# A change to a kernel

A Trainium2 kernel in raw Bass. Each change is traced through the code before it is run; then its result is given, and at the end why.

## The inputs

From the reference program:

~~~python
kernel_name = 'mk_conv_seq_d4_conv_nchw512_r2_ae8121'
~~~

The reference program's inputs, by name, type and shape:

~~~text
x: float32 [8, 256, 32, 32]
L0_conv_gn_scale: float32 [256]
L0_conv_gn_bias: float32 [256]
L0_conv_qkv_w: float32 [768, 256]
L0_conv_qkv_b: float32 [768]
L0_conv_proj_w: float32 [256, 256]
L0_conv_proj_b: float32 [256]
L1_conv_Wa: float32 [192, 256]
L1_conv_Wo: float32 [256, 128]
L1_conv_gamma: float32 [1]
L2_conv_gn_weight: float32 [256]
L2_conv_gn_bias: float32 [256]
L2_conv_qkv_weight: float32 [768, 256]
L2_conv_qkv_bias: float32 [768]
L2_conv_proj_weight: float32 [256, 256]
L2_conv_proj_bias: float32 [256]
L3_conv_gamma: float32 [256]
L3_conv_beta: float32 [256]
L3_conv_w_qkv: float32 [768, 256]
L3_conv_w_out: float32 [256, 256]
L3_conv_b_out: float32 [256]
~~~

## The kernel

This version passes the check below. Parts that the changes do not touch are left out, as marked.

~~~python
from contextlib import ExitStack
import concourse.bass as bass
from concourse import mybir
F32 = mybir.dt.float32
F32R = mybir.dt.float32r
BF16 = mybir.dt.bfloat16
ALU = mybir.AluOpType
ACT = mybir.ActivationFunctionType
AX_X = mybir.AxisListType.X
P = 128
B = 8
C = 256
N = 1024
T = C // P
HEADS = 8
DH = C // HEADS
HPT = P // DH
QW = 512
NQ = N // QW
KC = N // P
QT = QW // P
HC1 = 32
VC1 = C // 2
EPS = 1e-5
SCALE = float(DH) ** -0.5
SPLIT = 3 * DH
MAXROW = SPLIT
ROWS = MAXROW + 2 * HPT
SCORE_BANKS = 2
MAX_BANKS = 3
SIDE_BANKS = 2
PROB_SLOTS = 4
POOLED = 8
STEPS = {1: KC // HPT, 2: KC, 3: KC}
MAXIMA = {1: QT * NQ, 2: HPT * QT * NQ, 3: HPT * QT * NQ}
LAG = 2 * HPT
DIVIDE_EVERY = 2
AFTER_FINISH = 17
KEYS_BY = 29
LAST_PIECE = 30
START_MAX = 1
FIRST_MAX = 14
ROW_GAP = 2
ROW_SLOTS = 6
MOST_MAXIMA = 3
AHEAD = 3
BEHIND = 4
PIECE_AHEAD = 2
COLS = {name: T * i for i, name in enumerate(
# ... lines 50 to 52 left out
CONST_COLS = 3 * P + T
def normalise(layer):
    return ([("stats", layer, t, i) for t in range(T) for i in range(NQ)]
            + [("norm", layer), ("side", layer, "mean"), ("power", layer), ("affine", layer)]
            + [("apply", layer, t, i) for t in range(T) for i in range(NQ)])
def split_operand(layer, m):
    return [x for i in range(NQ) for x in (("side", layer, "qk", m, i), ("stack", layer, m, i))]
def side(layer, what, n):
    return [("side", layer, what, i) for i in range(n)]
def channel_attention(first):
    if first:
        return (normalise(0) + side(0, "rows", 2) + side(0, "turn", KC // 2))
    return ([("side", 0, "gram"), ("side", 0, "keys"), [("side", 0, "logits"), ("softmax0",)]]
            + [("side", 0, x) for x in ("attv", "attb", "projb", "mix")] + side(0, "out", T * NQ))
def before_layer1():
    return split_operand(1, 0) + side(1, "v", 2)
def after_layer1(rest=True):
    more = split_operand(2, 0) + split_operand(2, 1) + side(2, "v", KC // 2)
    return side(1, "out", T * NQ) + [("save",)] + normalise(2) + (more if rest else [])
def chunks(piece):
    if piece[0] != "side":
        return 1
    return {"qk": T, "v": T, "out": 1 if piece[1] == 1 else T, "gram": KC, "keys": T, "mix": T}.get(piece[2], 1)
def cut(pieces):
    return [x for piece in pieces for x in [("begin", c) + piece[1:] for c in range(chunks(piece) - 1)] + [piece]]
def spread(first, last, pieces):
    pieces = cut(pieces)
    return [(first + (last - first) * (2 * i + 1) // (2 * len(pieces)), x) for i, x in enumerate(pieces)]
def group_sequence():
    after = AFTER_FINISH
    end = LAST_PIECE
    slots = KC * HPT
    late2_qk = split_operand(2, 2) + split_operand(2, 3)
    out3 = side(3, "out", T * NQ) + [("store",)]
    late2 = [(2, 0, spread(0, after, late2_qk[:4]) + spread(after, end, late2_qk[4:] + out3))]
    late2_first = [(2, 0, spread(0, end, late2_qk))]
    def layer2(prior, following):
        q3 = split_operand(3, 0) + split_operand(3, 1) if prior else []
        a = [(0, ("load",))] if following else []
        if prior:
            a += zip((1, 2, 3, 4, 5, 8, 13, 15, 17, 18, 19, 20), normalise(3))
            early = [x for x in q3[:4] if x[0] == "side"]
            q3 = [x for x in q3 if x not in early]
            a += spread(22, end, early)
        a.append((21, ("reload",)))
        late = []
        if following:
            a += zip((10, 12, 14, 16, 17, 20, 26, 27), normalise(0))
            late = [*zip((0, 1, 2, 3), normalise(0)[-T * NQ:])]
        turned = (side(0, "rows", 2) + side(0, "turn", KC // 2)) if following else []
        v3 = side(3, "v", KC // 2) if prior else []
        c = channel_attention(False) if following else []
        more = spread(4, KEYS_BY, q3[2:4] + turned + c[:3] + q3[4:])
        return [(2, 1, a), (2, 2, [(0, x) for x in q3[:2]] + late + more), (2, 3, spread(0, end, c[3:] + v3))]
    out2 = side(2, "out", T * NQ)
    layer1 = [(1, 0, []), (1, 1, [])]
    q3 = split_operand(3, 2) + split_operand(3, 3)
    early3 = [x for x in q3[:4] if x[0] == "side"]
    out1 = after_layer1(False)
    def gap(pieces):
        return (None, None, pieces)
    first = ([gap([("load",)] + channel_attention(True) + channel_attention(False) + before_layer1())] + layer1
             + [gap(after_layer1())] + late2_first)
    second = layer2(False, True) + [gap(out2 + before_layer1())] + layer1 + [gap(after_layer1())] + late2_first
    steady = (layer2(True, True)
              + [(3, 0, spread(0, 12, before_layer1()) + spread(after, end, out2),
                  [(3, 1, 12, 0, 12), (1, 0, 8, 14, 21), (1, 0, None, 22, 22), (1, 1, 8, 23, 29)]),
                 (1, 0, [], [(1, 1, None, 2, 2), (3, 1, 10, 0, 7)]),
                 (1, 1, spread(0, 6, early3), [(3, 1, 10, 0, 4), (3, 1, None, 6, 6)]),
                 (3, 1, spread(0, 12, [x for x in q3 if x not in early3])
                  + spread(after, end, out1[:T * NQ + 1]),
                  [(3, 2, 32, FIRST_MAX, slots - 7), (3, 2, None, slots - 5, slots - 5)]),
                 (3, 2, [*zip((0, 1, 2, 3, 4, 9, 10, 15, 17, 18, 19, 20), out1[T * NQ + 1:])]
                  + spread(20, KEYS_BY, split_operand(2, 0) + split_operand(2, 1))),
                 (3, 3, spread(0, end, side(2, "v", KC // 2)))] + late2)
    rest3 = [(3, 1, []), (3, 2, []), (3, 3, []), gap(out3)]
    last2 = layer2(True, False) + [(3, 0, spread(0, after, q3[:4]) + spread(after, end, out2 + q3[4:]))] + rest3
    last3 = ([gap(normalise(3) + split_operand(3, 0) + split_operand(3, 1) + side(3, "v", KC // 2)),
              (3, 0, spread(0, end, q3))] + rest3)
    return [first, second, steady, last2, last3]
RUNS = [1, 1, B - 2, 1, 1]
STEADY = 2
def flat(pieces):
    return [x for piece in pieces for x in (piece if isinstance(piece, list) else [piece])]
class Load:
    HAND_OVER = 1.0
    def __init__(self):
        self.tensor = self.vector = self.scalar = 0.0
        self.exps, self.maxes = [0.0] * SCORE_BANKS, [0.0] * MAX_BANKS
    def product(self, length):
        self.tensor += length
        return self.tensor + self.HAND_OVER
    def on_scalar(self, ready, length):
        self.scalar = max(self.scalar, ready) + length
        return self.scalar
    def on_vector(self, ready, length):
        self.vector = max(self.vector, ready) + length
        return self.vector
    def room(self):
        return self.maxes[-MAX_BANKS] <= self.tensor
    def add(self, e):
        kind = e[0]
# ... lines 155 to 160 left out
        elif kind in ("value", "values"):
# ... lines 162 to 164 left out
        elif kind == "evacuate":
            self.on_scalar(self.tensor + self.HAND_OVER, 4.4)
        elif kind == "begin":
            self.product(4)
        elif kind == "side":
            what = e[2]
            ready = self.product({"mean": 0.2, "rows": 0.5, "turn": 2, "attb": 0.2, "projb": 0.2}.get(what, 4))
            if what in ("mean", "attb", "projb", "out"):
                self.on_vector(ready, 3 if what == "out" else 1)
            else:
                ready = self.on_scalar(ready, 2.4)
                if what == "qk":
                    self.on_vector(ready + self.HAND_OVER, 2.8)
        elif kind == "maxrow":
            self.on_scalar(self.product(0.4), 2.2)
        elif kind in ("stats", "divide", "split", "softmax0", "norm", "affine"):
            self.on_vector(self.tensor, {"stats": 2.8, "divide": 5, "split": 2, "softmax0": 6}.get(kind, 1.5))
        elif kind == "apply":
            self.on_scalar(self.tensor, 2.2)
def plans():
    out = []
    late = []
    divides = []
    load = Load()
    def close(plan, pieces):
        while [x[0] for x in plan if x[0] in ("begin", "side")][-1:] == ["begin"]:
            plan += flat([pieces.pop(0)[1]])
    def advance(plan, pieces=()):
        x = late.pop(0)
        if x[0] == "values" and x[3] == STEPS[x[1]] - 1:
            close(plan, pieces)
        plan.append(x)
        if x[0] == "values" and x[3] == STEPS[x[1]] - 1:
            plan += [("finish",) + x[1:3], ("evacuate",) + x[1:3]]
            divides.extend(("divide",) + x[1:3] + (i,) for i in range(QT))
    turns = group_sequence()
    for n, groups in enumerate(turns):
        plan = []
        sought = {}
        counted = [0]
        def room():
            for e in plan[counted[0]:]:
                load.add(e)
            counted[0] = len(plan)
            return load.room()
        def seek(layer, g, count):
            first = sought.get((layer, g), 0)
            sought[layer, g] = first + count
            return [("max", layer, g, a) for a in range(first, first + count)]
        def starved(piece, slot):
            room()
            return (piece[0] <= slot + PIECE_AHEAD and piece[1][0] in ("begin", "side", "stack")
                    and piece[1][-1] != "mean" and load.exps[-SCORE_BANKS] > load.tensor + 1)
        for at, (layer, g, pieces, *maxima) in enumerate(groups):
# ... lines 219 to 237 left out
            for slot in range(slots):
# ... lines 239 to 251 left out
                                             and (room() or done < due - BEHIND)):
                            plan += seek(to_layer, to_g, 1)
                            done, here = done + 1, here + 1
                        placed[to_layer, to_g] = done
                        if slot == high and sought[to_layer, to_g] == MAXIMA[to_layer]:
                            plan.append(("split", to_layer, to_g))
                if divides and slot % DIVIDE_EVERY == 0:
                    plan.append(divides.pop(0))
                while pieces and (pieces[0][0] <= slot or slot == slots - 1 or starved(pieces[0], slot)):
                    plan += flat([pieces.pop(0)[1]])
                while j == HPT - 1 and len(late) > LAG:
                    advance(plan, pieces)
        out.append(plan)
    assert not late and not divides
    return out
class Events:
    def __init__(self, all_plans, events_of, weight=lambda e: 1):
        self.rank, self.events, self.weight = [], [], weight
        for plan in all_plans:
# ... lines 271 to 280 left out
    def number(self, turn, e):
        return self.start[turn.n] + self.events[turn.n].index(e)
    def events_before(self, turn, here):
        return sum(turn.place[e] < turn.place[here] for e in self.events[turn.n])
    def slot(self, turn, e):
        assert self.total[STEADY] % PROB_SLOTS == 0
        return self.number(turn, e) % PROB_SLOTS
class Turn:
    def __init__(self, eng, all_plans, n, used=()):
        self.eng, self.n, self.plan = eng, n, all_plans[n]
        self.place = {}
        for i, e in enumerate(self.plan):
            self.place[e] = i
        self.base, self.used = {}, set()
        if n == STEADY:
            name = eng.engine.name
            self.values = [eng.alloc_register(f"awaited{i}_{name}") for i in range(2)]
            for i, events in enumerate(used):
                self.base[events] = eng.alloc_register(f"before{i}_{name}")
                eng.reg_mov(self.base[events], events.start[n] + events.ahead)
    def value(self, events, more):
        if self.n != STEADY:
            return events.start[self.n] + events.ahead + more
        self.used.add(events)
        assert events in self.base, events.events[self.n][:3]
        if more == 0:
            return self.base[events]
        self.values.reverse()
        self.eng.reg_add(self.values[0], self.base[events], more)
        return self.values[0]
    def before(self, events):
        return self.value(events, 0)
    def after(self, events, e, less=0):
        return self.value(events, events.rank[self.n][e] - less)
    def until(self, events, here):
        n = sum(events.weight(e) for e in events.events[self.n] if self.place[e] < self.place[here])
        return self.value(events, n)
    def last(self, events, any_of, here, at=None):
        ranks = [events.rank[self.n][e] for e in any_of
                 if e in events.rank[self.n] and self.place[at or e] < self.place[here]]
        if ranks:
            return self.value(events, max(ranks))
        prior = [self.n - 1] + ([self.n] if self.n == STEADY else [])
        back = [events.total[i] - events.rank[i][e] for i in prior for e in any_of
                if i >= 0 and e in events.rank[i]]
        return self.value(events, -min(back)) if back else None
    def steps_back(self, starts, start, n):
        i = starts.events[self.n].index(start) - n
        if i >= 0:
            return starts.events[self.n][i]
        prior = [self.n - 1] + ([self.n] if self.n == STEADY else [])
        found = {starts.events[k][i] for k in prior if k >= 0}
        assert len(found) <= 1
        return found.pop() if found else None
    def end(self):
        assert self.used == set(self.base), [x.events[self.n][:2] for x in set(self.base) - self.used]
        for events, register in self.base.items():
            self.eng.reg_add(register, register, events.total[self.n])
def build(nc, x, wqk0T, wv0, wp0T, rows0, waT1, woT1, wqkv2T, wp2T, wqkv3T, wp3T, cols, consts, scratch, out):
    PLANS = plans()
    def when(test, weight=lambda e: 1):
        return Events(PLANS, lambda e: [e] if test(e) else [], weight)
    LOADS_X = when(lambda e: e[0] == "load", lambda e: 16)
    SAVES = when(lambda e: e[0] == "save", lambda e: 16)
    RELOADS = when(lambda e: e[0] == "reload", lambda e: 16)
    STORES = when(lambda e: e[0] == "store", lambda e: 16)
    SIDE = when(lambda e: e[0] in ("side", "maxrow", "finish"))
    assert SIDE.total[STEADY] % SIDE_BANKS == 0
    def bank_of(n, e):
        return (SIDE.start[n] + SIDE.rank[n][e] - 1) % SIDE_BANKS
    class SideEvents(Events):
        def __init__(self, bank):
            by_turn = [[e for e in SIDE.events[n] if bank_of(n, e) == bank] for n in range(len(PLANS))]
            super().__init__(by_turn, lambda e: [e])
    SIDES = [SideEvents(bank) for bank in range(SIDE_BANKS)]
    MAXES = when(lambda e: e[0] == "max")
    SCORES = when(lambda e: e[0] == "score")
    VALUES = when(lambda e: e[0] == "values")
    GROUPS = when(lambda e: e[0] == "finish")
    SPLITS = when(lambda e: e[0] == "split")
    ROWS_PLACED = when(lambda e: e[0] == "maxrow", lambda e: 16)
    NORMS = when(lambda e: e[0] == "norm")
    SOFTMAX0 = when(lambda e: e[0] == "softmax0")
    PIECES = when(lambda e: e[0] == "side" and e[2] == "qk")
    STEP_STARTS = when(lambda e: e[0] == "score" and e[4] == 0)
    def adds(e):
        if e[0] != "values":
            return []
        _, layer, g, s = e
        tiles = range(HPT * s, HPT * (s + 1)) if layer == 1 else [s]
        return [("add", layer, g, a) for a in tiles if a and (layer == 1 or a < POOLED)]
    ADDS = Events(PLANS, adds)
    STACKED = [Events(PLANS, lambda e, s=s: [e] if e[0] == "stack" and e[-1] % 2 == s else [],
                      lambda e: 16 * (6 if e[1] == 1 else 3)) for s in range(2)]
    OWN = {"stats": 1, "norm": 2, "softmax0": 4, "split": 2, "divide": 1}
    def own_steps(e):
        if e[0] == "affine":
            return 6 if e[1] == 0 else 3
        if e[0] == "side":
            return 1 if e[2] == "mean" else 0
        return OWN.get(e[0], 0)
    VSTEPS = when(own_steps, own_steps)
    ctx = ExitStack()
    with ctx:
        def sb(name, shape, dt=F32):
            return ctx.enter_context(nc.sbuf_tensor(name, shape, dt))
        def sem(name):
            return ctx.enter_context(nc.semaphore(name))
# ... lines 389 to 408 left out
        att = sb("att", [P, T, N])
        att1 = att[:, 1, :]
# ... lines 411 to 413 left out
        stats = sb("stats", [P, T, NQ, 6])
# ... lines 415 to 431 left out
        attb = sb("attb", [P, T])
# ... lines 433 to 435 left out
        Q = sb("Q", [P, HEADS, N], F32R)
        K = sb("K", [P, HEADS, N], F32R)
# ... lines 438 to 440 left out
        negmax = sb("negmax", [P, QT * HPT])
        maxsplit = sb("maxsplit", [P, QT * HPT, 2], BF16)
        prob = [sb(f"prob{i}", [P, HPT, QW]) for i in range(PROB_SLOTS)]
        acc = sb("acc", [P, HPT, QW])
        max_rows = sb("max_rows", [P, QW], F32R)
        sums = sb("sums", [P, QW])
        psum = ctx.enter_context(nc.psum_tensor("psum", [P, 8, QW], F32))
        score_bank = [psum[:, i, :] for i in range(SCORE_BANKS)]
        max_bank = [psum[:, SCORE_BANKS + i, :] for i in range(MAX_BANKS)]
        values_bank = psum[:, 5, :]
        side_banks = [psum[:, 6 + i, :] for i in range(SIDE_BANKS)]
        loaded = sem("loaded")
        kones = sem("kones")
# ... lines 454 to 466 left out
        side_frees = [sem(f"side{i}_free") for i in range(SIDE_BANKS)]
# ... lines 468 to 481 left out
        evacuated = sem("evacuated")
        group_done = sem("group_done")
        turned = sem("turned")
        NEEDS = {("side", 0, "gram"): ("side", 0, "turn", KC // 2 - 1), ("side", 0, "keys"): ("side", 0, "gram"),
# ... lines 486 to 489 left out
        SEMAPHORES = [
            (x_loaded, LOADS_X), (saved, SAVES), (reloaded, RELOADS), (stored, STORES), (vstep, VSTEPS),
            (moments_ready, NORMS), (var_ready, NORMS), (rstd_ready, NORMS), (affine_ready, NORMS), (h_ready, NORMS),
            *zip(side_fulls, SIDES), *zip(side_frees, SIDES), (hi_ready, PIECES), (lo_ready, PIECES),
            (stacked[0], STACKED[0]), (stacked[1], STACKED[1]), (l0_ready, SOFTMAX0), (l0_exp, SOFTMAX0),
            (l0T_ready, SOFTMAX0), (max_full, MAXES), (max_free, MAXES), (maxsplit_ready, SPLITS),
            (rows_placed, ROWS_PLACED),
            (score_full, SCORES), (exp_done, SCORES), (prob_used, VALUES), (added, ADDS),
            (evacuated, GROUPS), (group_done, GROUPS)]
        def col(name, t=None):
            a = COLS[name]
            return cols_sb[:, a:a + T] if t is None else cols_sb[:, a + t:a + t + 1]
        def image(ap, b):
            return ap[b].rearrange("(t p) n -> p t n", p=P)
        LOADS = [(wqk0_sb, wqk0T), (wv0_sb, wv0), (wp_sb[0], wp0T), (wa1_sb, waT1), (wqkv_sb[2], wqkv2T),
                 (wp_sb[2], wp2T), (wqkv_sb[3], wqkv3T), (wp_sb[3], wp3T)]
        N_LOADS = len(LOADS) + 4
        def head_rows(j):
            return slice(DH * j, DH * (j + 1))
        def filled(b, e):
            bank = bank_of(b.n, e)
            return side_fulls[bank], b.after(SIDES[bank], e)
        def taken(b, e):
            bank = bank_of(b.n, e)
            return side_frees[bank], b.after(SIDES[bank], e)
        def run(eng, program, used):
            for n in range(len(PLANS)):
                b = Turn(eng, PLANS, n, used)
                if n == STEADY:
                    with eng.Fori(n - 1, n - 1 + RUNS[n]) as number:
                        program(b, number)
                        b.end()
                else:
                    program(b, sum(RUNS[:n]) - 1)
        @block.sync
        def _(sp):
            for semaphore, events in SEMAPHORES:
                if events.ahead:
                    sp.sem_inc(semaphore, events.ahead)
            for dst, src in LOADS:
                sp.dma_start(dst[:, :, :], src.rearrange("(t p) o -> p t o", p=P)).then_inc(loaded, 16)
            sp.dma_start(wo1_sb[:, :], woT1).then_inc(loaded, 16)
            sp.dma_start(rows0_sb[:, :], rows0).then_inc(loaded, 16)
# ... lines 533 to 589 left out
        def _(pool):
            pool.memset(K[MAXROW:ROWS, :, :].bitcast(F32), 0.0).then_inc(kones, 1)
            for j in range(HPT):
                for t in range(T):
                    pool.wait_ge(kones, 1 + 2 * (T * j + t))
                    pool.memset(K[MAXROW:MAXROW + 2 * j + 2, HPT * t + j, :].bitcast(F32), 1.0).then_inc(kones, 1)
                    pool.wait_ge(kones, 2 + 2 * (T * j + t))
                    pool.memset(K[MAXROW:MAXROW + max(2 * j, 1), HPT * t + j, :].bitcast(F32),
                                0.0 if j else 1.0).then_inc(kones, 1)
            pool.wait_ge(set_up, 4)
            def program(b, number):
                for e in b.plan:
                    if e[0] == "power":
                        pool.wait_ge(var_ready, b.after(NORMS, ("norm", e[1])))
                        pool.tensor_tensor(rstd[:, :], gvar[:, :], half_power[:, :], ALU.pow).then_inc(rstd_ready, 1)
                    elif e[0] == "values":
                        _, layer, g, s = e
                        slot, before = prob[VALUES.slot(b, e)], prob[VALUES.slot(b, e) - 1]
                        for add in adds(e):
                            a = add[3]
                            j = a % HPT if layer == 1 else HPT - 1
                            pool.wait_ge(exp_done, b.last(SCORES, [("score", layer, g, s, j)], e))
                            if layer == 1:
                                total, this, first = acc[:, 0, :], slot[:, j, :], slot[:, 0, :]
                            else:
                                total, this, first = acc[:, :, :], slot[:, :, :], before[:, :, :]
                            if a == 1:
                                pool.wait_ge(evacuated, b.until(GROUPS, e))
                            else:
                                pool.wait_ge(added, b.after(ADDS, add, 1))
                            pool.tensor_tensor(total, first if a == 1 else total, this, ALU.add).then_inc(added, 1)
            run(pool, program, [NORMS, SCORES, GROUPS, ADDS])
        @block.scalar
        def _(act):
            act.wait_ge(loaded, 16 * N_LOADS)
            act.activation(ident_bf[:, :], const_sb[:, IDENT:IDENT + P], ACT.Identity).then_inc(set_up, 1)
            def program(b, number):
                for e in b.plan:
# ... lines 628 to 643 left out
                    elif e[0] == "side":
# ... lines 645 to 667 left out
                        elif what == "v":
                            act.wait_ge(*filled(b, e))
                            i, per = e[3], KC // 2 if layer == 1 else 2
                            act.copy(vT[layer][:, per * i:per * (i + 1), :],
                                     side_bank.rearrange("p (a c) -> p a c", a=per)).then_inc(side_free, 1)
                    elif e[0] == "softmax0":
                        act.wait_ge(l0_ready, b.after(SOFTMAX0, e))
                        act.activation(l0[:, :, :], l0[:, :, :], ACT.Exp, scale=SCALE).then_inc(l0_exp, 1)
                    elif e[0] == "maxrow":
                        if ROWS_PLACED.start[b.n] + ROWS_PLACED.rank[b.n][e] > 16:
                            act.wait_ge(rows_placed, b.after(ROWS_PLACED, e, 16))
                        act.wait_ge(*filled(b, e))
                        n = 2 if e[1] == 1 else 2 * HPT
                        act.copy(max_rows[MAXROW:MAXROW + n, :], side_bank[MAXROW:MAXROW + n, :]).then_inc(side_free, 1)
                    elif e[0] == "evacuate":
                        _, layer, g = e
                        act.wait_ge(*filled(b, ("finish", layer, g)))
                        dst = att1 if layer == 1 else att[:, g // NQ, :]
                        act.copy(dst[:, (g % NQ) * QW:(g % NQ + 1) * QW], values_bank).then_inc(evacuated, 1)
                        before = GROUPS.rank[b.n][("finish", layer, g)] - 1
                        if GROUPS.start[b.n] + before:
                            act.wait_ge(group_done, b.value(GROUPS, before))
                        act.copy(sums[:, :], side_banks[bank_of(b.n, ("finish", layer, g))]).then_inc(
                            side_frees[bank_of(b.n, ("finish", layer, g))], 1)
                    elif e[0] == "score":
                        _, layer, g, s, j = e
                        start = ("score", layer, g, s, 0)
                        if j == 0:
                            lead = STEP_STARTS.start[b.n] - VALUES.start[b.n]
                            used = lead + STEP_STARTS.events[b.n].index(start) + 1 - PROB_SLOTS
                            if VALUES.start[b.n] + used > 0:
                                act.wait_ge(prob_used, b.value(VALUES, used))
                            old = b.steps_back(STEP_STARTS, start, PROB_SLOTS)
                            if old is not None:
                                _, old_layer, old_g, old_s, _ = old
                                a = HPT * old_s + HPT - 1 if old_layer == 1 else max(1, old_s)
                                if old_layer == 1 or old_s < POOLED:
                                    at = ("values", old_layer, old_g, old_s if old_layer == 1 else a)
                                    act.wait_ge(added, b.last(ADDS, [("add", old_layer, old_g, a)], e, at))
                        act.wait_ge(score_full, b.after(SCORES, e))
                        act.activation(prob[STEP_STARTS.slot(b, start)][:, j, :],
                                       score_bank[(SCORES.rank[b.n][e] - 1) % SCORE_BANKS], ACT.Exp,
                                       scale=1.0 if layer == 1 else SCALE).then_inc(exp_done, 1)
            run(act, program, [ROWS_PLACED, GROUPS, NORMS, STORES, *SIDES, *STACKED, SOFTMAX0, SCORES, VALUES, ADDS])
        @block.vector
        def _(dve):
            dve.wait_ge(loaded, 16 * N_LOADS)
            dve.memset(ones[:, :], 1.0).then_inc(set_up, 1)
            dve.memset(half_power[:, :], -0.5).then_inc(set_up, 1)
            dve.memset(count_n[:, :], float(N)).then_inc(set_up, 1)
            dve.wait_ge(biased, 1)
            dve.tensor_tensor(projb2[:, :], side_banks[0][:, 0:T], col("proj2_b"), ALU.add).then_inc(biased, 1)
            def program(b, number):
                for e in b.plan:
                    steps = [0]
                    if e in SIDE.rank[b.n]:
                        bank = bank_of(b.n, e)
                        side_bank, side_full, side_free = side_banks[bank], side_fulls[bank], side_frees[bank]
                    def own(ins):
                        steps[0] += 1
                        ins.then_inc(vstep, 1)
                        dve.wait_ge(vstep, b.after(VSTEPS, e, own_steps(e) - steps[0]))
                    if e[0] == "stats":
                        _, layer, t, i = e
# ... lines 732 to 757 left out
                    elif e[0] == "softmax0":
# ... lines 759 to 762 left out
                        dve.tensor_tensor(l0[:, :, :], logits, l0max[:, :].unsqueeze(2).broadcast_to([P, T, DH]),
                                          ALU.subtract).then_inc(l0_ready, 1)
                        dve.wait_ge(l0_ready, b.after(SOFTMAX0, e))
                        dve.sem_inc(side_frees[bank], 1)
                        dve.wait_ge(l0_exp, b.after(SOFTMAX0, e))
                        own(dve.tensor_reduce(l0sum[:, :], l0[:, :, :], AX_X, ALU.add))
                        own(dve.reciprocal(l0sum[:, :], l0sum[:, :]))
# ... lines 770 to 773 left out
                    elif e[0] == "side":
                        layer, what = e[1], e[2]
                        if what == "mean":
                            dve.wait_ge(*filled(b, e))
                            dve.tensor_copy(gm[:, :, :].rearrange("p t s -> p (t s)"),
                                            side_bank[:, 0:2 * T]).then_inc(side_free, 1)
                            dve.wait_ge(*taken(b, e))
                            own(dve.tensor_tensor(small[:, :], gm[:, :, 0], gm[:, :, 0], ALU.mult))
                            dve.scalar_tensor_tensor(gvar[:, :], gm[:, :, 1], EPS, small[:, :], ALU.add,
                                                     ALU.subtract).then_inc(var_ready, 1)
                        elif what == "attb":
                            dve.wait_ge(*filled(b, e))
                            dve.tensor_copy(attb[:, :], side_bank[:, 0:T]).then_inc(side_free, 1)
                        elif what == "projb":
                            dve.wait_ge(*filled(b, e))
                            dve.tensor_tensor(projb0[:, :], side_bank[:, 0:T], col("proj0_b"),
                                              ALU.add).then_inc(side_free, 1)
                        elif what == "qk":
                            dve.wait_ge(hi_ready, b.after(PIECES, e))
                            m, i = e[3], e[4]
                            if layer == 1:
                                dve.tensor_tensor(lo[i][0:2 * HC1, :], side_bank[0:2 * HC1, :],
                                                  hi[i][0:2 * HC1, :].bitcast(F32), ALU.subtract).then_inc(lo_ready, 1)
                            else:
                                bias = col(("bq2", "bk2")[m % 2], m // 2) if layer == 2 else 0.0
                                dve.scalar_tensor_tensor(lo[i][:, :], side_bank, bias, hi[i][:, :].bitcast(F32),
                                                         ALU.add, ALU.subtract).then_inc(lo_ready, 1)
                            dve.wait_ge(lo_ready, b.after(PIECES, e))
                            dve.sem_inc(side_free, 1)
                        elif what == "out":
# ... lines 804 to 823 left out
                            if i == T * NQ - 1:
                                dve.wait_ge(*taken(b, e))
                    elif e[0] == "max":
                        _, layer, g, a = e
                        dve.wait_ge(max_full, b.after(MAXES, e))
                        bank = max_bank[(MAXES.rank[b.n][e] - 1) % MAX_BANKS]
                        dve.tensor_reduce(maxpart[layer][:, a // NQ, a % NQ:a % NQ + 1], bank, AX_X,
                                          ALU.max).then_inc(max_free, 1)
                    elif e[0] == "split":
                        _, layer, g = e
                        n = MAXIMA[layer] // NQ
                        dve.wait_ge(max_free, b.after(MAXES, ("max", layer, g, MAXIMA[layer] - 1)))
                        own(dve.tensor_reduce(negmax[:, 0:n], maxpart[layer][:, 0:n, :], AX_X, ALU.max, negate=True))
                        if ROWS_PLACED.start[b.n] + ROWS_PLACED.rank[b.n][("maxrow", layer, g)] > 16:
                            dve.wait_ge(rows_placed, b.after(ROWS_PLACED, ("maxrow", layer, g), 16))
                        own(dve.tensor_copy(maxsplit[:, 0:n, 0], negmax[:, 0:n]))
                        dve.tensor_tensor(maxsplit[:, 0:n, 1], negmax[:, 0:n], maxsplit[:, 0:n, 0],
                                          ALU.subtract).then_inc(maxsplit_ready, 1)
                    elif e[0] == "divide":
                        _, layer, g, i = e
                        part = slice(i * P, (i + 1) * P)
                        dst = (att1 if layer == 1 else att[:, g // NQ, :])[:, (g % NQ) * QW:(g % NQ + 1) * QW]
                        if i == 0:
                            dve.wait_ge(evacuated, b.last(GROUPS, [("finish", layer, g)], e))
                            dve.wait_ge(*taken(b, ("finish", layer, g)))
                        own(dve.reciprocal(sums[:, part], sums[:, part]))
                        ins = dve.tensor_tensor(dst[:, part], dst[:, part], sums[:, part], ALU.mult)
                        if i == QT - 1:
                            ins.then_inc(group_done, 1)
                    assert steps[0] == own_steps(e), (e, steps)
            run(dve, program, [ROWS_PLACED, LOADS_X, VSTEPS, NORMS, *SIDES, SOFTMAX0, PIECES, RELOADS, MAXES, GROUPS])
        @block.tensor
        def _(pe):
            pe.wait_ge(loaded, 16 * N_LOADS)
            pe.wait_ge(set_up, 4)
            pe.wait_ge(kones, 1 + 2 * HEADS)
            for ot in range(T):
# ... lines 861 to 866 left out
            def program(b, number):
                for e in b.plan:
# ... lines 869 to 881 left out
                    if piece[0] == "side":
                        layer, what = piece[1], piece[2]
                        def share(parts):
                            parts = list(parts)
                            n = chunks(piece)
                            return parts[chunk * len(parts) // n:(chunk + 1) * len(parts) // n]
# ... lines 888 to 892 left out
                        elif what == "rows":
                            pe.wait_ge(h_ready, b.after(NORMS, ("norm", 0)))
                            if e[3] == 0:
                                for t in range(T):
# ... lines 897 to 904 left out
                        elif what == "turn":
                            for a in range(2):
                                for t in range(T):
                                    kt = 2 * piece[3] + a
                                    ins = pe.transpose(side_bank[:, a * C + t * P:a * C + (t + 1) * P],
                                                       ha[:, t, kt * P:(kt + 1) * P], ident)
                        elif what == "gram":
                            for t, kt in share((t, kt) for t in range(T) for kt in range(KC)):
                                ins = pe.matmul(side_bank[:, t * C:(t + 1) * C], hT[:, kt, t * P:(t + 1) * P],
                                                hT[:, kt, :], start=(kt == 0), stop=(kt == KC - 1))
                        elif what == "keys":
                            for it in share(range(T)):
                                dst = side_bank[:, it * C:(it + 1) * C]
# ... lines 918 to 980 left out
                                                    start=(t == 0), stop=(t == T - 1))
                        elif what == "out":
                            i = piece[3]
                            ot, part = i // NQ, slice((i % NQ) * QW, (i % NQ + 1) * QW)
                            if layer != 0 and i == 0 and chunk == 0:
                                g = NQ - 1 if layer == 1 else T * NQ - 1
                                pe.wait_ge(group_done, b.last(GROUPS, [("finish", layer, g)], e))
                            if layer == 1:
                                ins = pe.matmul(side_bank, wo1_sb[:, ot * P:(ot + 1) * P], att1[:, part],
                                                start=True, stop=True)
                            else:
                                w, src = (mixT, ha) if layer == 0 else (wp_sb[layer], att)
                                for t in share(range(T)):
# ... lines 994 to 997 left out
                    elif e[0] == "max":
                        _, layer, g, a = e
                        r = MAXES.rank[b.n][e]
                        if MAXES.start[b.n] + r > MAX_BANKS:
                            pe.wait_ge(max_free, b.after(MAXES, e, MAX_BANKS))
                        half = slice((a % NQ) * QW, (a % NQ + 1) * QW)
                        if a == 0 and (layer == 1 and g == 0 or layer != 1 and g % NQ == 0):
# ... lines 1005 to 1074 left out
                    elif e[0] == "finish":
                        _, layer, g = e
                        add = ("add", layer, g, (KC if layer == 1 else POOLED) - 1)
                        at = ("values", layer, g, STEPS[1] - 1 if layer == 1 else POOLED - 1)
                        pe.wait_ge(added, b.last(ADDS, [add], e, at))
                        for j in range(HPT):
                            ins = pe.matmul(side_bank[head_rows(j), :], ones[:, :], acc[:, 0 if layer == 1 else j, :],
                                            start=(layer == 1 or POOLED == KC), stop=True, tile_position=(0, DH * j))
                        ins.then_inc(side_full, 1)
            run(pe, program, [ROWS_PLACED, *SIDES, NORMS, SOFTMAX0, GROUPS, MAXES, *STACKED, SPLITS, SCORES, ADDS])
def kernel(**inputs):
    import numpy as np
    import concourse.bacc as bacc
    from concourse.bass_utils import run_bass_kernel_spmd
    a = {k: np.asarray(v) for k, v in inputs.items()}
    def column(v):
        return v.reshape(T, P).T
    def beside(v):
        return v.reshape(T, HPT, DH, -1).transpose(0, 2, 1, 3).reshape(v.shape)
    def qkv(w):
        return np.concatenate([beside(w[:C]), beside(w[C:2 * C]), w[2 * C:]]).T
    cols = [a["L0_conv_gn_scale"], a["L0_conv_gn_bias"], a["L0_conv_qkv_b"][2 * C:], a["L0_conv_proj_b"],
            a["L2_conv_gn_weight"], a["L2_conv_gn_bias"], beside(a["L2_conv_qkv_bias"][:C]),
            beside(a["L2_conv_qkv_bias"][C:2 * C]), a["L2_conv_qkv_bias"][2 * C:], a["L2_conv_proj_bias"],
            a["L3_conv_gamma"], a["L3_conv_beta"], a["L3_conv_b_out"], np.broadcast_to(a["L1_conv_gamma"], (C,))]
    consts = np.zeros((P, CONST_COLS), np.float32)
    for i in range(P):
        consts[i, IDENT + i] = 1.0
        for at, width in ((MEAN8, C // 32), (MEAN32, C // 8)):
            consts[i, at + i // width * width:at + (i // width + 1) * width] = 1.0 / width
    arrays = {
        "x": a["x"].reshape(B, C, N),
        "wqk0T": a["L0_conv_qkv_w"][:2 * C].T, "wv0": a["L0_conv_qkv_w"][2 * C:], "wp0T": a["L0_conv_proj_w"].T,
        "rows0": a["L0_conv_qkv_b"][:2 * C].reshape(1, 2 * C),
        "waT1": a["L1_conv_Wa"].T, "woT1": a["L1_conv_Wo"].T,
        "wqkv2T": qkv(a["L2_conv_qkv_weight"]), "wp2T": a["L2_conv_proj_weight"].T,
        "wqkv3T": qkv(a["L3_conv_w_qkv"]), "wp3T": a["L3_conv_w_out"].T,
        "cols": np.concatenate([column(v) for v in cols], axis=1), "consts": consts,
    }
    arrays = {k: np.ascontiguousarray(v) for k, v in arrays.items()}
    nc = bacc.Bacc("TRN2", target_bir_lowering=False, num_devices=1)
    args = {k: nc.dram_tensor(f"in_{k}", v.shape, F32, kind="ExternalInput").ap() for k, v in arrays.items()}
    scratch = nc.dram_tensor("scratch", (B, C, N), F32, kind="Internal").ap()
    out = nc.dram_tensor("out_0", (B, C, N), F32, kind="ExternalOutput").ap()
    build(nc, **args, scratch=scratch, out=out)
    r = run_bass_kernel_spmd(nc, [{f"in_{k}": v for k, v in arrays.items()}], core_ids=[0])
    return r.results[0]["out_0"].reshape(B, C, 32, 32)
~~~

## The check

Each version is built for the chip and then run in the instruction-level simulator with its race detector on. The run must end, and the outputs must be finite and agree with the reference within bounds. A version can fail by a data race, a semaphore race, a deadlock, NaN or inf, wrong values, a read of memory that it has not written, or a refusal by the build. The simulator fills memory that was never written with NaN and refuses most reads of bytes that still belong to an earlier tile.

## Change 1, to the kernel above

~~~diff
--- before.py
+++ after.py
@@ -34,7 +34,6 @@
 STEPS = {1: KC // HPT, 2: KC, 3: KC}
 MAXIMA = {1: QT * NQ, 2: HPT * QT * NQ, 3: HPT * QT * NQ}
 LAG = 2 * HPT
-DIVIDE_EVERY = 2
 AFTER_FINISH = 17
 KEYS_BY = 29
 LAST_PIECE = 30
@@ -168,17 +167,18 @@
             self.product(4)
         elif kind == "side":
             what = e[2]
-            ready = self.product({"mean": 0.2, "rows": 0.5, "turn": 2, "attb": 0.2, "projb": 0.2}.get(what, 4))
-            if what in ("mean", "attb", "projb", "out"):
-                self.on_vector(ready, 3 if what == "out" else 1)
+            ready = self.product({"mean": 0.2, "rows": 0.5, "turn": 2, "turnsum": 1, "scale": 2,
+                                  "attb": 0.2, "projb": 0.2}.get(what, 4))
+            if what in ("mean", "attb", "projb", "out", "turnsum", "scale"):
+                self.on_vector(ready, 3 if what in ("out", "scale") else 1)
             else:
                 ready = self.on_scalar(ready, 2.4)
                 if what == "qk":
                     self.on_vector(ready + self.HAND_OVER, 2.8)
         elif kind == "maxrow":
             self.on_scalar(self.product(0.4), 2.2)
-        elif kind in ("stats", "divide", "split", "softmax0", "norm", "affine"):
-            self.on_vector(self.tensor, {"stats": 2.8, "divide": 5, "split": 2, "softmax0": 6}.get(kind, 1.5))
+        elif kind in ("stats", "split", "softmax0", "norm", "affine"):
+            self.on_vector(self.tensor, {"stats": 2.8, "split": 2, "softmax0": 6}.get(kind, 1.5))
         elif kind == "apply":
             self.on_scalar(self.tensor, 2.2)
 def plans():
@@ -193,10 +193,12 @@
         x = late.pop(0)
         if x[0] == "values" and x[3] == STEPS[x[1]] - 1:
             close(plan, pieces)
+            plan += divides
+            divides.clear()
         plan.append(x)
         if x[0] == "values" and x[3] == STEPS[x[1]] - 1:
             plan += [("finish",) + x[1:3], ("evacuate",) + x[1:3]]
-            divides.extend(("divide",) + x[1:3] + (i,) for i in range(QT))
+            divides.extend(("side", x[1], what, x[2]) for what in ("turnsum", "scale"))
     turns = group_sequence()
     for n, groups in enumerate(turns):
         plan = []
@@ -255,7 +257,9 @@
                         placed[to_layer, to_g] = done
                         if slot == high and sought[to_layer, to_g] == MAXIMA[to_layer]:
                             plan.append(("split", to_layer, to_g))
-                if divides and slot % DIVIDE_EVERY == 0:
+                if divides and (divides[0][2] == "turnsum" and slot % HPT == HPT - 1
+                                or divides[0][2] == "scale" and slot % HPT == 1):
+                    close(plan, pieces)
                     plan.append(divides.pop(0))
                 while pieces and (pieces[0][0] <= slot or slot == slots - 1 or starved(pieces[0], slot)):
                     plan += flat([pieces.pop(0)[1]])
@@ -357,6 +361,7 @@
     SCORES = when(lambda e: e[0] == "score")
     VALUES = when(lambda e: e[0] == "values")
     GROUPS = when(lambda e: e[0] == "finish")
+    SCALED = when(lambda e: e[0] == "side" and e[2] == "scale")
     SPLITS = when(lambda e: e[0] == "split")
     ROWS_PLACED = when(lambda e: e[0] == "maxrow", lambda e: 16)
     NORMS = when(lambda e: e[0] == "norm")
@@ -372,7 +377,7 @@
     ADDS = Events(PLANS, adds)
     STACKED = [Events(PLANS, lambda e, s=s: [e] if e[0] == "stack" and e[-1] % 2 == s else [],
                       lambda e: 16 * (6 if e[1] == 1 else 3)) for s in range(2)]
-    OWN = {"stats": 1, "norm": 2, "softmax0": 4, "split": 2, "divide": 1}
+    OWN = {"stats": 1, "norm": 2, "softmax0": 4, "split": 2}
     def own_steps(e):
         if e[0] == "affine":
             return 6 if e[1] == 0 else 3
@@ -444,6 +449,7 @@
         acc = sb("acc", [P, HPT, QW])
         max_rows = sb("max_rows", [P, QW], F32R)
         sums = sb("sums", [P, QW])
+        inverse = sb("inverse", [P, QT, HPT])
         psum = ctx.enter_context(nc.psum_tensor("psum", [P, 8, QW], F32))
         score_bank = [psum[:, i, :] for i in range(SCORE_BANKS)]
         max_bank = [psum[:, SCORE_BANKS + i, :] for i in range(MAX_BANKS)]
@@ -495,7 +501,7 @@
             (l0T_ready, SOFTMAX0), (max_full, MAXES), (max_free, MAXES), (maxsplit_ready, SPLITS),
             (rows_placed, ROWS_PLACED),
             (score_full, SCORES), (exp_done, SCORES), (prob_used, VALUES), (added, ADDS),
-            (evacuated, GROUPS), (group_done, GROUPS)]
+            (evacuated, GROUPS), (group_done, SCALED)]
         def col(name, t=None):
             a = COLS[name]
             return cols_sb[:, a:a + T] if t is None else cols_sb[:, a + t:a + t + 1]
@@ -512,6 +518,13 @@
         def taken(b, e):
             bank = bank_of(b.n, e)
             return side_frees[bank], b.after(SIDES[bank], e)
+        def taken_last(b, e, here):
+            at = [n for n in ([b.n] if e in b.place and b.place[e] < b.place[here] else
+                              [b.n - 1] + ([b.n] if b.n == STEADY else []))]
+            banks = {bank_of(n, e) for n in at}
+            assert len(banks) == 1, (b.n, e)
+            bank = banks.pop()
+            return side_frees[bank], b.last(SIDES[bank], [e], here)
         def run(eng, program, used):
             for n in range(len(PLANS)):
                 b = Turn(eng, PLANS, n, used)
@@ -684,9 +697,8 @@
                         act.wait_ge(*filled(b, ("finish", layer, g)))
                         dst = att1 if layer == 1 else att[:, g // NQ, :]
                         act.copy(dst[:, (g % NQ) * QW:(g % NQ + 1) * QW], values_bank).then_inc(evacuated, 1)
-                        before = GROUPS.rank[b.n][("finish", layer, g)] - 1
-                        if GROUPS.start[b.n] + before:
-                            act.wait_ge(group_done, b.value(GROUPS, before))
+                        if SCALED.start[b.n] + SCALED.events_before(b, e):
+                            act.wait_ge(group_done, b.until(SCALED, e))
                         act.copy(sums[:, :], side_banks[bank_of(b.n, ("finish", layer, g))]).then_inc(
                             side_frees[bank_of(b.n, ("finish", layer, g))], 1)
                     elif e[0] == "score":
@@ -708,7 +720,7 @@
                         act.activation(prob[STEP_STARTS.slot(b, start)][:, j, :],
                                        score_bank[(SCORES.rank[b.n][e] - 1) % SCORE_BANKS], ACT.Exp,
                                        scale=1.0 if layer == 1 else SCALE).then_inc(exp_done, 1)
-            run(act, program, [ROWS_PLACED, GROUPS, NORMS, STORES, *SIDES, *STACKED, SOFTMAX0, SCORES, VALUES, ADDS])
+            run(act, program, [ROWS_PLACED, SCALED, NORMS, STORES, *SIDES, *STACKED, SOFTMAX0, SCORES, VALUES, ADDS])
         @block.vector
         def _(dve):
             dve.wait_ge(loaded, 16 * N_LOADS)
@@ -781,6 +793,19 @@
                             own(dve.tensor_tensor(small[:, :], gm[:, :, 0], gm[:, :, 0], ALU.mult))
                             dve.scalar_tensor_tensor(gvar[:, :], gm[:, :, 1], EPS, small[:, :], ALU.add,
                                                      ALU.subtract).then_inc(var_ready, 1)
+                        elif what == "turnsum":
+                            g = e[3]
+                            dve.wait_ge(*filled(b, e))
+                            turned_sums = side_bank.rearrange("p (q j c) -> p q j c", q=QT, j=HPT)
+                            dve.reciprocal(inverse[:, :, :], turned_sums[:, :, :, 0]).then_inc(side_free, 1)
+                        elif what == "scale":
+                            g = e[3]
+                            dst = (att1 if layer == 1 else att[:, g // NQ, :])[:, (g % NQ) * QW:(g % NQ + 1) * QW]
+                            dve.wait_ge(evacuated, b.last(GROUPS, [("finish", layer, g)], e))
+                            dve.wait_ge(*filled(b, e))
+                            dve.tensor_tensor(dst, side_bank, dst, ALU.mult).then_inc(group_done, 1)
+                            dve.wait_ge(group_done, b.after(SCALED, e))
+                            dve.sem_inc(side_free, 1)
                         elif what == "attb":
                             dve.wait_ge(*filled(b, e))
                             dve.tensor_copy(attb[:, :], side_bank[:, 0:T]).then_inc(side_free, 1)
@@ -839,19 +864,8 @@
                         own(dve.tensor_copy(maxsplit[:, 0:n, 0], negmax[:, 0:n]))
                         dve.tensor_tensor(maxsplit[:, 0:n, 1], negmax[:, 0:n], maxsplit[:, 0:n, 0],
                                           ALU.subtract).then_inc(maxsplit_ready, 1)
-                    elif e[0] == "divide":
-                        _, layer, g, i = e
-                        part = slice(i * P, (i + 1) * P)
-                        dst = (att1 if layer == 1 else att[:, g // NQ, :])[:, (g % NQ) * QW:(g % NQ + 1) * QW]
-                        if i == 0:
-                            dve.wait_ge(evacuated, b.last(GROUPS, [("finish", layer, g)], e))
-                            dve.wait_ge(*taken(b, ("finish", layer, g)))
-                        own(dve.reciprocal(sums[:, part], sums[:, part]))
-                        ins = dve.tensor_tensor(dst[:, part], dst[:, part], sums[:, part], ALU.mult)
-                        if i == QT - 1:
-                            ins.then_inc(group_done, 1)
                     assert steps[0] == own_steps(e), (e, steps)
-            run(dve, program, [ROWS_PLACED, LOADS_X, VSTEPS, NORMS, *SIDES, SOFTMAX0, PIECES, RELOADS, MAXES, GROUPS])
+            run(dve, program, [ROWS_PLACED, LOADS_X, VSTEPS, NORMS, *SIDES, SOFTMAX0, PIECES, RELOADS, MAXES, GROUPS, SCALED])
         @block.tensor
         def _(pe):
             pe.wait_ge(loaded, 16 * N_LOADS)
@@ -908,6 +922,17 @@
                                     kt = 2 * piece[3] + a
                                     ins = pe.transpose(side_bank[:, a * C + t * P:a * C + (t + 1) * P],
                                                        ha[:, t, kt * P:(kt + 1) * P], ident)
+                        elif what == "turnsum":
+                            pe.wait_ge(*taken_last(b, ("finish", layer, piece[3]), e))
+                            for qt in range(QT):
+                                ins = pe.transpose(side_bank[:, qt * P:(qt + 1) * P], sums[:, qt * P:(qt + 1) * P], ident)
+                        elif what == "scale":
+                            pe.wait_ge(*taken_last(b, ("side", layer, "turnsum", piece[3]), e))
+                            for qt in range(QT):
+                                for j in range(HPT):
+                                    ins = pe.matmul(side_bank[head_rows(j), qt * P:(qt + 1) * P],
+                                                    inverse[:, qt, j:j + 1].broadcast_to([P, DH]), ident,
+                                                    start=True, stop=True, tile_position=(0, DH * j))
                         elif what == "gram":
                             for t, kt in share((t, kt) for t in range(T) for kt in range(KC)):
                                 ins = pe.matmul(side_bank[:, t * C:(t + 1) * C], hT[:, kt, t * P:(t + 1) * P],
@@ -984,7 +1009,7 @@
                             ot, part = i // NQ, slice((i % NQ) * QW, (i % NQ + 1) * QW)
                             if layer != 0 and i == 0 and chunk == 0:
                                 g = NQ - 1 if layer == 1 else T * NQ - 1
-                                pe.wait_ge(group_done, b.last(GROUPS, [("finish", layer, g)], e))
+                                pe.wait_ge(group_done, b.last(SCALED, [("side", layer, "scale", g)], e))
                             if layer == 1:
                                 ins = pe.matmul(side_bank, wo1_sb[:, ot * P:(ot + 1) * P], att1[:, part],
                                                 start=True, stop=True)
@@ -1081,7 +1106,7 @@
                             ins = pe.matmul(side_bank[head_rows(j), :], ones[:, :], acc[:, 0 if layer == 1 else j, :],
                                             start=(layer == 1 or POOLED == KC), stop=True, tile_position=(0, DH * j))
                         ins.then_inc(side_full, 1)
-            run(pe, program, [ROWS_PLACED, *SIDES, NORMS, SOFTMAX0, GROUPS, MAXES, *STACKED, SPLITS, SCORES, ADDS])
+            run(pe, program, [ROWS_PLACED, *SIDES, NORMS, SOFTMAX0, GROUPS, SCALED, MAXES, *STACKED, SPLITS, SCORES, ADDS])
 def kernel(**inputs):
     import numpy as np
     import concourse.bacc as bacc
~~~

### Trace

1. The hunks in order.
 - `DIVIDE_EVERY` goes.
 - `Load.add` prices "turnsum" and "scale" and forgets "divide".
 - `advance` flushes `divides` before a group's last "values", and now queues two side pieces per group in place of four divides.
 - The slot loop places turnsum at `slot % HPT == HPT - 1` and scale at `slot % HPT == 1`, after `close`.
 - `SCALED` is added, and `OWN` loses "divide".
 - SBUF gains `inverse` [128, 4, 4], 64 bytes a partition.
 - `group_done` is now counted by `SCALED`.
 - `taken_last` is added.
 - ACT's wait before the `sums` copy changes to `SCALED`.
 - DVE gains two side branches and loses "divide". PE gains two branches. The "out" wait moves to the scale event. The register lists change.

2. Placement. `HPT` = 4, and a layer 2 or 3 group has 32 slots. Lines 219 to 251 are left out, so the exact contents of `late` are partly unseen. If it holds four entries a step, LAG = 8 is two steps. The preceding group's step 6 then leaves at slot 3 and step 7 at slot 7, where finish, evacuate and the two new pieces are queued. The divides test comes earlier in each slot, so turnsum lands at 11 and scale at 13. The old divides took 8, 10, 12 and 14. Pieces that read the result start at AFTER_FINISH = 17, or 15 with PIECE_AHEAD, so scale still precedes them.

3. Does a short layer 1 group (8 slots) overrun? Finish (3,0) comes at slot 7 of (1,0), turnsum at 3 and scale at 5 of (1,1). Finish (1,0) comes at slot 7 of (1,1). Should any remain, `plan += divides` places both before the next finish. At most one group's pair is outstanding.

4. Could `last(SCALED, ...)` in "out" fall back to the prior turn? That needs scale to sit after "out". out1 starts at 17 or later in (3,1), with scale (1,1) at 13. out2 in (3,0) follows scale (2,3) at 13. out3 in the final (2,0) follows scale (3,3) at 13. Turns ending with (2,0) leave that finish to the next turn's slot 7, so its finish, turnsum and scale share a turn. The gap groups' flush is in the left-out lines and is unchanged by the diff.

5. Can a new side event fall between the chunks of an open piece and overwrite its bank? Both insertion points in the diff call `close`, which pops pieces until the last of "begin"/"side" is a "side". The slot that is last in a group flushes all pieces, so an open "begin" always belongs to the current list.

6. Bank parity. Every finish adds two events to `SIDE`, so `SIDE.total[STEADY] % 2` is unchanged. `bank_of`, `SIDES` and the counts of `side_fulls`/`side_frees` are all derived from the same plan. Each new event must increment full once and free once. Turnsum's free comes on the reciprocal. Scale's comes through `dve.sem_inc(side_free, 1)` after `dve.wait_ge(group_done, b.after(SCALED, e))`, so the multiply has finished reading the bank. The full increment is PE's common tail, left out, which serves every side piece.

7. Who writes `sums` before the transposes? ACT's `act.copy(sums...)` increments the finish bank's free count. PE waits `taken_last(b, ("finish", layer, piece[3]), e)`; finish is earlier in the same turn, so the list `at` is `[b.n]`, one bank, and `last` returns finish's rank. All 128 rows are filled, because finish writes four 32-row heads.

8. Can ACT overwrite `sums` while PE still transposes it? ACT waits `b.until(SCALED, e)`, all scales placed before this evacuate, the previous group's included (step 3). A scale increment follows `filled(b, e)` for scale. PE issued that product after the transposes, and the Trainium skill's TensorE page states that matmuls start and complete in program order. For n = 0 and no prior scale, the `if` skips the wait correctly.

9. `inverse`. DVE writes it, 16 values a partition. PE's scale waits turnsum's free, which the reciprocal increments on completion. The next reciprocal waits the next turnsum's full, after the earlier scale's matmuls, and DVE itself waited on that scale's full. The write-after-read is ordered too.

10. Values. Transposing `sums[:, qt*128:(qt+1)*128]` gives [query, 32j + c]. Column c = 0 of `"p (q j c)"` is head j's sum, with c = 512/16 = 32. The product with `lhsT` = inverse column broadcast to [128, 32] and `rhs` = `ident` gives out[m, n] = inverse[n]. It lands at rows 32j and columns 128qt: for qt = 3, j = 3, rows 96–127, columns 384–511. Then `dst * side_bank` equals the old division. The operands are fp32, and each product adds one nonzero term.

11. `start=True` sixteen times in one bank: does a later start destroy columns already written? The Trainium skill's PSUM page says `first_mm` clears bits, not data, over bank × quadrant. Nothing accumulates here, so each region keeps its data.

12. Operand rules. `tensor_tensor(dst, side_bank, dst)` has one PSUM input. The strided PSUM read is fp32 and element aligned. The transposes fill 4 × 128 = 512 columns, one bank. `tile_position=(0, DH * j)` matches output partition 32j with K = 128, M = 32.

13. The removed block's waits were `evacuated`, `taken(finish)` and its own vsteps. Scale keeps `evacuated`. The second served DVE's read of `sums`, which now belongs to PE with its own wait (step 7). The vsteps go with `OWN["divide"]`, and `own_steps` returns 0 for the new pieces, matching `steps[0]`.

14. `att` reuse. ACT's evacuate into `dst` waits finish's full. PE issues finish after any older "out" that read `att`, and that "out" waited on `group_done`. The att1 alias is read by out1 in (3,1), well before (3,2)'s evacuate in (3,3).

15. `b.end()` demands that each listed Events is used. DVE uses GROUPS for `evacuated` and SCALED in scale; ACT uses SCALED; PE uses SCALED in "out". PE keeps GROUPS, whose only remaining use must lie in left-out lines. The values bank must be guarded by `evacuated` there, though this stays unseen. ACT drops GROUPS, and its one printed use has gone.

16. Deadlock. Each engine walks the plan in order, and every new wait names an earlier event or a stage of the same one: ACT copies sums → PE transposes → DVE inverts → PE spreads → DVE multiplies. ACT's `group_done` wait looks only at earlier scales. No cycle forms.

17. No fault stands. The riskiest access is ACT's rewrite of `sums`, closed by `act.wait_ge(group_done, b.until(SCALED, e))`. What remains is the left-out planning code and register bookkeeping. The forecast is a pass.

Verdict before the run: it passes the check (chance of passing: 82 in 100).

### Result

The version passed the check. It also gave the right result on a Trainium2 chip.

## Why change 1 passed

A near version failed with a data race:

~~~text
RaceCondition: Single-core race (core 0)
WRITE(sums) without proper synchronization with prior op READ(sums) which is PE instruction #189, but this WRITE is only synchronized with PE instructions through #188.
Prior Instruction I-7949 :  PE Matmult wait:S[side0_free]>=13 out=[dt.float32@psum_set+3072:[[4096, 128], [1, 128]]] in=[dt.float32@const_sb_set:[[386, 128], [1, 128]], dt.float32@sums_set:[[512, 128], [1, 128]]] start_tensor_calc=True stop_tensor_calc=True is_transpose=True tile_size=(128, 128) tile_position=(0, 0) 
[cut]
~~~

From that version to this one:

~~~diff
--- before.py
+++ after.py
@@ -194,4 +194,6 @@
         if x[0] == "values" and x[3] == STEPS[x[1]] - 1:
             close(plan, pieces)
+            plan += divides
+            divides.clear()
         plan.append(x)
         if x[0] == "values" and x[3] == STEPS[x[1]] - 1:
~~~

The easiest place to break is ACT's rewrite of the single `sums` buffer. ACT guards it with `act.wait_ge(group_done, b.until(SCALED, e))`, and `until` counts only scales whose place in the plan precedes this "evacuate". A turnsum and scale still sitting in `divides` when the next group finishes are therefore not waited for. That rule comes from the code.

`plan += divides` and `divides.clear()`, ahead of a group's last "values", put the pending pair before the next "finish" and "evacuate". The wait then includes that scale, whose increment follows PE's transposes of `sums`.

The near version differs only in lacking those two lines. Its message names a WRITE(sums) synchronised with PE through #188 and an unsynchronised read by #189, a transpose (`is_transpose=True`) reading `sums_set` into `psum_set+3072`. 3072 / 512 is bank 6, `side_banks[0]`: a turnsum transpose. The write is likely the next group's `act.copy(sums[:, :], ...)`.

Which group is not named. Likely it is (1,0) in the first turn: its finish is the 25th SIDE event there, if both maxrows come before, and so the 13th on bank 0, matching `side0_free>=13`. The next group's finish between would put turnsum back on bank 0. The gap code is left out, so this stays likely.

The trace in hindsight. Step 3, with step 8, decided it: "`plan += divides` places both before the next finish", so `until(SCALED, e)` includes the previous scale.

One step is stated too strongly. Step 4, "out1 starts at 17 or later in (3,1)": `spread(after, end, ...)` over five pieces gives 17 + 13 // 10 = 18 for the first, and `starved` with `PIECE_AHEAD` 2 can take it at 16. That is still after 13.

Steps 2 and 3 rested on a guess about `late`. The near version's race shows that a pair does stay pending past a finish somewhere, so the flush is necessary. Steps 4, 6 and 15 leaned on left-out lines (gap flush, PE's full increment, PE's GROUPS use). The pass settles that these build and run; the slot numbers remain unconfirmed.

To carry over. When a wait's target is counted from events placed earlier in a static plan, and the reader of a single buffer becomes a deferred event, check that every pending reader is placed before the next writer, including where a group is followed by a gap or a short group.
